# A change to a kernel

A Trainium2 kernel in Tile for eight cores. Each change is traced through the code before it is run; then its result is given, and at the end why.

## The reference

~~~python
import numpy as np
import jax
import jax.numpy as jnp
def _softmax(x, axis=-1):
    return jax.nn.softmax(x, axis=axis)
def _gelu(x):
    return jax.nn.gelu(x, approximate=True)
def _silu(x):
    return jax.nn.silu(x)
def _sigmoid(x):
    return jax.nn.sigmoid(x)
def _layernorm(x, axis=-1, eps=1e-05):
    m = jnp.mean(x, axis=axis, keepdims=True)
    v = jnp.var(x, axis=axis, keepdims=True)
    return (x - m) / jnp.sqrt(v + eps)
def _scatter_add(tgt, idx, src, axis=0):
    return tgt.at[idx].add(src)
def _segment_sum(src, seg, n):
    return jax.ops.segment_sum(src, seg, n)
kernel_name = 'mk_seq_preln_d1_jaxref_r8_780300'
def setup_float32(seed: int=0):
    np.random.seed(seed)
    _w = jnp.asarray
    def _L0_attn_setup():
        import jax, jax.numpy as jnp
        import numpy as np
        NUM_HEADS = 16
        def _l2_normalize_complex(z):
            n = jnp.sqrt(jnp.sum(jnp.abs(z) ** 2, axis=-1, keepdims=True))
            return z / n
        key = jax.random.key(0)
        k1, k2, k3, k4 = jax.random.split(key, 4)
        B, S, D = (4, 512, 256)
        scale = 1.0 / np.sqrt(D)
        return {'x': jax.random.normal(k1, (B, S, D), dtype=jnp.float32), 'W_q': jax.random.normal(k2, (D, D), dtype=jnp.float32) * scale, 'W_kv': jax.random.normal(k3, (D, D), dtype=jnp.float32) * scale, 'W_o': jax.random.normal(k4, (D, D), dtype=jnp.float32) * scale}
    _L0_attn_in = _L0_attn_setup()
    def _L0_ffn_setup():
        import jax, jax.numpy as jnp
        import numpy as np
        B_, S, D = (2, 256, 256)
        F_ = 1024
        R = 16
        H = 16
        HD = D // H
        MOD_SCALE = 0.1
        EPS = 1e-06
        def _rmsnorm(x, w):
            v = jnp.mean(x * x, axis=-1, keepdims=True)
            return x * jax.lax.rsqrt(v + EPS) * w
        def _attention(x, Wq, Wk, Wv, Wo):
            b, s, d = x.shape
            q = (x @ Wq.T).reshape(b, s, H, HD)
            k = (x @ Wk.T).reshape(b, s, H, HD)
            v = (x @ Wv.T).reshape(b, s, H, HD)
            scores = jnp.einsum('bqhd,bkhd->bhqk', q, k) / np.sqrt(HD).astype(np.float32)
            causal = jnp.tril(jnp.ones((s, s), bool))
            scores = jnp.where(causal, scores, jnp.finfo(scores.dtype).min)
            probs = jax.nn.softmax(scores, axis=-1)
            out = jnp.einsum('bhqk,bkhd->bqhd', probs, v).reshape(b, s, d)
            return out @ Wo.T
        key = jax.random.key(0)
        ks = jax.random.split(key, 12)
        sd = 0.02
        return {'hidden_states': jax.random.normal(ks[0], (B_, S, D), jnp.float32), 'ln1_w': jnp.ones((D,), jnp.float32), 'ln2_w': jnp.ones((D,), jnp.float32), 'Wq': jax.random.normal(ks[1], (D, D), jnp.float32) * sd, 'Wk': jax.random.normal(ks[2], (D, D), jnp.float32) * sd, 'Wv': jax.random.normal(ks[3], (D, D), jnp.float32) * sd, 'Wo': jax.random.normal(ks[4], (D, D), jnp.float32) * sd, 'A': jax.random.normal(ks[5], (D, R), jnp.float32) * (0.01 / np.sqrt(D)), 'B': jax.random.normal(ks[6], (R, F_), jnp.float32) * (0.01 / np.sqrt(R)), 'W_in_base': jax.random.normal(ks[7], (F_, D), jnp.float32) * sd, 'W_up_base': jax.random.normal(ks[8], (F_, D), jnp.float32) * sd, 'W_down': jax.random.normal(ks[9], (D, F_), jnp.float32) * sd}
    _L0_ffn_in = _L0_ffn_setup()
    _d = {'L0_attn_x': _L0_attn_in['x'], 'L0_attn_W_q': _L0_attn_in['W_q'], 'L0_attn_W_kv': _L0_attn_in['W_kv'], 'L0_attn_W_o': _L0_attn_in['W_o'], 'L0_ffn_ln1_w': _L0_ffn_in['ln1_w'], 'L0_ffn_ln2_w': _L0_ffn_in['ln2_w'], 'L0_ffn_Wq': _L0_ffn_in['Wq'], 'L0_ffn_Wk': _L0_ffn_in['Wk'], 'L0_ffn_Wv': _L0_ffn_in['Wv'], 'L0_ffn_Wo': _L0_ffn_in['Wo'], 'L0_ffn_A': _L0_ffn_in['A'], 'L0_ffn_B': _L0_ffn_in['B'], 'L0_ffn_W_in_base': _L0_ffn_in['W_in_base'], 'L0_ffn_W_up_base': _L0_ffn_in['W_up_base'], 'L0_ffn_W_down': _L0_ffn_in['W_down']}
    _x0 = _d['L0_attn_x']
    _d['L0_attn_x'] = jax.random.normal(jax.random.fold_in(jax.random.key(0), 1), (1, 1024, 256), dtype=_x0.dtype)
    del _x0
    return _d
def reference_float32(L0_attn_x, L0_attn_W_q, L0_attn_W_kv, L0_attn_W_o, L0_ffn_ln1_w, L0_ffn_ln2_w, L0_ffn_Wq, L0_ffn_Wk, L0_ffn_Wv, L0_ffn_Wo, L0_ffn_A, L0_ffn_B, L0_ffn_W_in_base, L0_ffn_W_up_base, L0_ffn_W_down):
    def _L0_attn_ref(x, W_q, W_kv, W_o):
        import jax, jax.numpy as jnp
        import numpy as np
        NUM_HEADS = 16
        def _l2_normalize_complex(z):
            n = jnp.sqrt(jnp.sum(jnp.abs(z) ** 2, axis=-1, keepdims=True))
            return z / n
        B, S, D = x.shape
        H = NUM_HEADS
        hd = D // H
        q = (x @ W_q.T).reshape(B, S, H, hd)
        kv = (x @ W_kv.T).reshape(B, S, H, hd)
        qf = jnp.fft.fft(q, axis=-1)
        kvf = jnp.fft.fft(kv, axis=-1)
        qf = _l2_normalize_complex(qf)
        kvf = _l2_normalize_complex(kvf)
        kvf = jnp.cumsum(kvf, axis=1)
        qv = qf * kvf
        values_hat = jnp.fft.ifft(qv, axis=-1).real.astype(x.dtype)
        values_hat = values_hat.reshape(B, S, D)
        return values_hat @ W_o.T
    def _L0_ffn_ref(hidden_states, ln1_w, ln2_w, Wq, Wk, Wv, Wo, A, B, W_in_base, W_up_base, W_down):
        import jax, jax.numpy as jnp
        import numpy as np
        B_, S, D = (2, 256, 256)
        F_ = 1024
        R = 16
        H = 16
        HD = D // H
        MOD_SCALE = 0.1
        EPS = 1e-06
        def _rmsnorm(x, w):
            v = jnp.mean(x * x, axis=-1, keepdims=True)
            return x * jax.lax.rsqrt(v + EPS) * w
        def _attention(x, Wq, Wk, Wv, Wo):
            b, s, d = x.shape
            q = (x @ Wq.T).reshape(b, s, H, HD)
            k = (x @ Wk.T).reshape(b, s, H, HD)
            v = (x @ Wv.T).reshape(b, s, H, HD)
            scores = jnp.einsum('bqhd,bkhd->bhqk', q, k) / np.sqrt(HD).astype(np.float32)
            causal = jnp.tril(jnp.ones((s, s), bool))
            scores = jnp.where(causal, scores, jnp.finfo(scores.dtype).min)
            probs = jax.nn.softmax(scores, axis=-1)
            out = jnp.einsum('bhqk,bkhd->bqhd', probs, v).reshape(b, s, d)
            return out @ Wo.T
        residual = hidden_states
        x = _rmsnorm(hidden_states, ln1_w)
        attn = _attention(x, Wq, Wk, Wv, Wo)
        mod = MOD_SCALE * jnp.tanh(attn @ A)
        h = _rmsnorm(residual, ln2_w)
        gate_pre = h @ W_in_base.T + mod * (h @ A) @ B
        gate = jax.nn.silu(gate_pre)
        up = h @ W_up_base.T
        mlp_out = gate * up @ W_down.T
        return residual + mlp_out
    x = L0_attn_x
    x = x + _L0_attn_ref(_layernorm(x, axis=-1), L0_attn_W_q, L0_attn_W_kv, L0_attn_W_o)
    x = x + _L0_ffn_ref(_layernorm(x, axis=-1), L0_ffn_ln1_w, L0_ffn_ln2_w, L0_ffn_Wq, L0_ffn_Wk, L0_ffn_Wv, L0_ffn_Wo, L0_ffn_A, L0_ffn_B, L0_ffn_W_in_base, L0_ffn_W_up_base, L0_ffn_W_down)
    return x
_drawn_inputs = setup_float32
def setup_float32(seed=0):
    import zlib
    import numpy as np
    out = dict(_drawn_inputs(seed))
    spreads = {'L0_ffn_ln1_w': (1.0, 0.6), 'L0_ffn_ln2_w': (1.0, 0.6)}
    factors = {'L0_ffn_Wq': 64.0,
     'L0_ffn_Wk': 64.0,
     'L0_ffn_Wv': 64.0,
     'L0_ffn_Wo': 64.0,
     'L0_ffn_A': 64.0,
     'L0_ffn_B': 64.0,
     'L0_ffn_W_in_base': 3.098,
     'L0_ffn_W_up_base': 3.048,
     'L0_ffn_W_down': 3.063}
    for name, (base, spread) in spreads.items():
        noise = np.random.default_rng([zlib.crc32(name.encode()), seed]).standard_normal(out[name].shape)
        drawn = base * np.exp(spread * noise) if base else spread * noise
        out[name] = jnp.asarray(drawn.astype(out[name].dtype))
    for name, factor in factors.items():
        out[name] = (out[name] * factor).astype(out[name].dtype)
    return out
def setup_inputs():
    return {k: jnp.asarray(v).astype(jnp.bfloat16) for k, v in setup_float32(0).items()}
def reference(**inputs):
    out = reference_float32(**{k: v.astype(jnp.float32) for k, v in inputs.items()})
    return jax.tree.map(lambda v: v.astype(jnp.bfloat16), out)
~~~

## The kernel

This version passes the check below.

~~~python
import numpy as np
import ml_dtypes
from concourse import mybir
import concourse.bass as bass
from concourse.replica_groups import CoreAddress, get_dma_mask_from_physical, logical_to_physical_core_id
AF = mybir.ActivationFunctionType
AL = mybir.AluOpType
AX = mybir.AxisListType
BF = mybir.dt.bfloat16
F32 = mybir.dt.float32
EN = mybir.EngineType
NEG = -1.0e30
ONES2 = 1.0019378662109375
ALL8 = ("core_a", "core_b", "hbm")
PLAN = '''
N00*4 N01*3 N00 N01 N00 N01*2 N11 R00 N11 R01 N11*2 R11 N10*4 M01 M00 R10 N20 E00a N20 S010*3 N20 S010 N20 S010*3
M11 R20 X010 S000*2 N21 S000*5 E11a N21*3 X000 M10 R21 S111*3 E10a S111*3 N31 S101*2 X111 S101 N31 S101*3 N31*2 P00
P01 R31 X101 M20 N30 S110*4 E20a N30*3 X110 S201 S211 S201 S211 S201 S211 R30 S201 S211 S201 S211 N40 X201 N40*2
S210 N40 S210*3 X211 P11 R40 M30 X210 S100 N41 S100*3 E30a S200 N41 S200 N41*2 S200 X100 S200 N50 S310 R41 S310*3
N50*2 N51 X200 S301 N51*2 S301*3 P10 R50 X310 M40 N60 S311*4 E40a N60*2 X301 N61 S300*3 N61 S300 N61 X311 P21 R60
X300 P20 M50 S411 S400 S411 S400 S411 S400 E50a S400 S410*2 X411 S410*2 P30 X400 M60 S401 S510 S401 S510 S401 X410
S510 E60d S510 S500 S510*2 S500*5 S600 S610 X401 S600 S610 S600 S610 X500 S600 S610 S600 S610 P31 P41 P40 H00 U10 n0
G00a U11 X600 T10 P51 T11 V10a P50 P61 P60 T00 W10a n1 T01 U00 W00d U01 V00d
'''.split()
def input_shard_spec():
    return {"L0_attn_x": (None, ALL8, None)}
def _constants():
    j = np.arange(8)
    d = np.arange(16)
    c = np.cos(2 * np.pi * np.outer(d, j) / 16)
    s = np.sin(2 * np.pi * np.outer(d, j) / 16)
    alt = (-1.0) ** d
    dre, dim = c / 4.0, -s / 4.0
    dim[:, 0] = alt / 4.0
    ga1, ga2, gb = c / 8.0, -c / 8.0, -s / 8.0
    ga1[:, 0] = 1.0 / 16
    ga2[:, 0] = alt / 16
    gb[:, 0] = 0.0
    e8 = np.eye(8)
    dft = np.concatenate([np.kron(e8, dre), np.kron(e8, dim)], 1)
    inv = np.concatenate([np.kron(e8, ga1), np.kron(e8, ga2), np.kron(e8, gb)], 1)
    w = np.array([1.0] + [2.0] * 7)
    ss = np.kron(np.eye(16), np.outer(w, np.ones(8)))
    ident = np.eye(128)
    i = np.arange(128)
    mask = np.where(i[None, :] <= i[:, None], 0.0, NEG)
    def halves(m):
        h = m.reshape(2, 64, 128).transpose(1, 0, 2).reshape(64, 256)
        return np.concatenate([h, h], 0)
    idh, mkh = halves(ident), halves(mask)
    for p in (63, 127):
        idh[p, 128:192], idh[p, 192:256] = 1.0, 0.0
        mkh[p, 192:256] = NEG
    bdm = (i[:, None] // 16 == np.arange(8)[None, :]).astype(float)
    crit = np.concatenate([dft, ident, ss], 1)
    rest = np.concatenate([inv, idh, mkh, bdm], 1)
    cen = np.concatenate([np.eye(256) - 1.0 / 256, np.full((256, 1), 1.0 / 256)], 1)
    sgn = np.concatenate([np.full((256,), -1.0), [1.0]])
    cen = np.concatenate([cen[:128], cen[128:], np.broadcast_to(sgn, (128, 257))], 1)
    before = (np.arange(8)[None, :] < np.arange(8)[:, None]).astype(np.float32)
    before = np.ascontiguousarray(np.broadcast_to(before[:, None, :], (8, 128, 8)))
    return crit.astype(ml_dtypes.bfloat16), rest.astype(ml_dtypes.bfloat16), cen.astype(ml_dtypes.bfloat16), before
def kernel(tc, ins, outs):
    nc = tc.nc
    out = outs[0]
    crit_np, rest_np, cen_np, before_np = _constants()
    crit_d = nc.inline_tensor(crit_np, name="c_crit")
    rest_d = nc.inline_tensor(rest_np, name="c_rest")
    cen_d = nc.inline_tensor(cen_np, name="c_cen")
    before_d = nc.inline_tensor(before_np, name="c_before")
    groups = [list(range(8))]
    mm = nc.tensor.matmul
    with tc.sbuf_pool(name="sb", bufs=1) as sb, tc.psum_pool(name="ps", bufs=1) as ps:
        uid = [0]
        def psum(tag, shape, dt=F32):
            uid[0] += 1
            return ps.tile(shape, dt, name=f"{tag}{uid[0]}", tag=tag, bufs={"nat": 2, "st": 3, "o": 1}[tag])
        def act(o, i, func, **kw):
            nc.scalar.activation(out=o, in_=i, func=func, **kw)
        def evac(eng, o, i):
            if eng == "a":
                act(o, i, AF.Copy)
            else:
                nc.vector.tensor_copy(out=o, in_=i)
        def sbt(name, shape, dt=BF):
            return sb.tile(shape, dt, name=name)
        x_sb = sbt("x_sb", [128, 256])
        crit = sbt("crit", [128, 384])
        rest = sbt("rest", [128, 712])
        cen = sbt("cen", [128, 771])
        wq1 = sbt("wq1", [128, 2, 256])
        wkv1 = sbt("wkv1", [128, 2, 256])
        wo1 = sbt("wo1", [128, 2, 256])
        before = sbt("before", [128, 8], F32)
        lnw = sbt("lnw", [128, 4])
        lnf = sbt("lnf", [128, 4], F32)
        wqk = sbt("wqk", [128, 4, 256])
        wv = sbt("wv", [128, 2, 256])
        woa = sbt("woa", [128, 2, 256])
        amat = sbt("amat", [128, 2, 16])
        bmat = sbt("bmat", [16, 1024])
        win = sbt("win", [128, 8, 256])
        wup = sbt("wup", [128, 8, 256])
        wdn = sbt("wdn", [128, 2, 1024])
        tot_all = sbt("tot_all", [128, 8, 2], F32)
        qk = sbt("qk", [128, 2, 8, 128])
        vall = sbt("vall", [128, 8, 34])
        mod_all = sbt("mod_all", [128, 8, 16])
        out_all = sbt("out_all", [128, 8, 256])
        wz = sbt("wz", [128, 128])
        eps = sbt("eps", [128, 2], F32)
        ones = sbt("ones", [128, 128], F32)
        mxt = [sbt(f"mxt{i}", [128, 3, 128]) for i in range(3)]
        dft, ident, ssw = crit[:, 0:128], crit[:, 128:256], crit[:, 256:384]
        inv = rest[:, 0:192]
        idh = rest[:, 192:448].rearrange("p (a b) -> p a b", a=2)
        mkh = rest[:, 448:704].rearrange("p (a b) -> p a b", a=2)
        bdm = rest[:, 704:712]
        order = tc.manual_schedule(engines={EN.PE, EN.Activation, EN.DVE, EN.Pool, EN.SP})
        coll = tc.collective(
            replica_groups=groups,
            shared_outs=[tot_all[:], qk[:], vall[:], mod_all[:], out_all[:]],
            sems=7,
        )
        with order:
            nc.scalar.preload_act_table_set("natural_log_exp_and_others")
            nc.sync.dma_start(out=x_sb[:], in_=ins["L0_attn_x"][0, :, :])
            nc.sync.dma_start(out=crit[:], in_=crit_d[:, :])
            nc.sync.dma_start(out=wkv1[:], in_=ins["L0_attn_W_kv"][:, :].rearrange("(b p) i -> p b i", p=128))
            nc.sync.dma_start(out=wq1[:], in_=ins["L0_attn_W_q"][:, :].rearrange("(b p) i -> p b i", p=128))
            nc.sync.dma_start(out=wo1[:], in_=ins["L0_attn_W_o"][:, :].rearrange("(b p) i -> p b i", p=128))
            nc.sync.dma_start(out=cen[:], in_=cen_d[:, :])
            nc.sync.dma_start(out=rest[:], in_=rest_d[:, :])
            nc.vector.memset(wz[:].bitcast(F32), 0.0)
            nc.vector.memset(eps[:, 0:1], 1e-5)
            nc.vector.memset(eps[:, 1:2], 1e-11)
            nc.vector.memset(qk[:, 0].rearrange("p a b -> p (a b)").bitcast(F32), 0.0)
            nc.gpsimd.memset(qk[:, 1].rearrange("p a b -> p (a b)").bitcast(F32), ONES2)
            nc.gpsimd.memset(vall[:].rearrange("p a b -> p (a b)").bitcast(F32), ONES2)
            for t in mxt:
                nc.gpsimd.memset(t[:].rearrange("p a b -> p (a b)").bitcast(F32), 0.0)
            nc.vector.memset(ones[:], 1.0)
            for n, key in enumerate(("L0_ffn_Wq", "L0_ffn_Wk")):
                nc.sync.dma_start(out=wqk[:, 2 * n:2 * n + 2, :], in_=ins[key][:, :].rearrange("(b p) i -> p b i", p=128))
            nc.sync.dma_start(out=wv[:], in_=ins["L0_ffn_Wv"][:, :].rearrange("(b p) i -> p b i", p=128))
            nc.sync.dma_start(out=woa[:], in_=ins["L0_ffn_Wo"][:, :].rearrange("(b p) i -> p b i", p=128))
            pid = nc.sync.partition_id()
            nc.sync.dma_start(out=before[:], in_=before_d[bass.ds(pid, 1), :, :].rearrange("a p r -> (a p) r"))
            src = ins["L0_ffn_W_in_base"][:, :].rearrange("(b p) i -> p b i", p=128)
            for h in range(2):
                nc.sync.dma_start(out=win[:, 2 * h:2 * h + 2, :], in_=src[:, 2 * h:2 * h + 2, :])
            nc.gpsimd.dma_start(out=amat[:], in_=ins["L0_ffn_A"][:, :].rearrange("(b p) i -> p b i", p=128))
            with nc.allow_non_contiguous_dma(reason="small strided parameter loads"):
                nc.gpsimd.dma_start(out=lnw[:, 0:2], in_=ins["L0_ffn_ln1_w"][:].rearrange("(b p) -> p b", p=128))
                nc.gpsimd.dma_start(out=lnw[:, 2:4], in_=ins["L0_ffn_ln2_w"][:].rearrange("(b p) -> p b", p=128))
        with coll as cc, tc.manual_schedule(engines={EN.PE, EN.Activation, EN.DVE, EN.Pool, EN.SP}):
            st6 = sbt("st6", [128, 6], F32)
            mv = sbt("mv", [128, 2], F32)
            rs = sbt("rs", [128, 1], F32)
            xl = sbt("xl", [128, 256])
            nc.vector.bn_stats(out=st6[:], in_=x_sb[:])
            nc.vector.bn_aggr(out=mv[:], in_=st6[:])
            act(rs[:], mv[:, 1:2], AF.Ln, bias=eps[:, 0:1])
            act(rs[:], rs[:], AF.Exp, scale=-0.5)
            nc.vector.tensor_scalar(out=xl[:], in0=x_sb[:], scalar1=mv[:, 0:1], scalar2=rs[:], op0=AL.subtract, op1=AL.mult)
            dmean = sbt("dmean", [128, 2, 128])
            nc.gpsimd.tensor_scalar(out=dmean[:, 0], in0=ident, scalar1=mv[:, 0:1], scalar2=None, op0=AL.mult)
            dm32 = sbt("dm32", [128, 128], F32)
            nc.gpsimd.tensor_scalar(out=dm32[:], in0=ident, scalar1=mv[:, 0:1], scalar2=None, op0=AL.mult)
            nc.gpsimd.tensor_tensor(out=dmean[:, 1], in0=dm32[:], in1=dmean[:, 0], op=AL.subtract)
            wf = sbt("wf", [128, 2, 2, 2, 128])
            xt = sbt("xt", [128, 2, 128])
            ob = psum("o", [128, 512])
            def warm(n, dst=None):
                d = psum("st", [128, 128])[:] if dst is None else dst
                for _ in range(n):
                    mm(d, lhsT=wz[:], rhs=wz[:], start=True, stop=True)
            def fold(n, w):
                for ib in range(2):
                    p = psum("st", [128, 2, 128])
                    for o in range(2):
                        mm(p[:, :, 64 * o:64 * o + 64], lhsT=w[:, o, ib * 128:(ib + 1) * 128],
                           rhs=dft.rearrange("p (c f) -> p c f", c=2), start=True, stop=True)
                    evac("ad"[ib], wf[:, n, ib], p[:])
            def spectra(n):
                p = psum("nat", [128, 2, 128])[:]
                for c in range(2):
                    for ib in range(2):
                        mm(p[:, c, :], lhsT=wf[:, n, ib, c, :], rhs=xt[:, ib, :], start=ib == 0, stop=ib == 1)
                sq = sbt(f"sq{n}", [128, 2, 128])
                act(sq[:], p, AF.Square)
                return p, sq
            def norms(n, sq):
                s_p = psum("st", [128, 128])
                for c in range(2):
                    mm(s_p[:], lhsT=ssw, rhs=sq[:, c], start=c == 0, stop=c == 1)
                r = sbt(f"rn{n}", [128, 128], F32)
                act(r[:], s_p[:], AF.Ln)
                act(r[:], r[:], AF.Exp, scale=-0.5)
                return r
            warm(22)
            fold(0, wkv1)
            xt_p = psum("nat", [128, 2, 128], BF)
            for b in range(2):
                nc.tensor.transpose(xt_p[:, b, :], xl[:, b * 128:(b + 1) * 128], ident)
            nc.vector.tensor_copy(out=xt[:], in_=xt_p[:])
            fold(1, wq1)
            spk, sqk = spectra(0)
            spq, sqq = spectra(1)
            wot = sbt("wot", [128, 2, 257])
            def wotr(vb):
                p = psum("st", [128, 257])
                for o in range(2):
                    mm(p[:], lhsT=wo1[:, o, vb * 128:(vb + 1) * 128], rhs=cen[:, 257 * o:257 * o + 257], start=o == 0, stop=o == 1)
                nc.vector.tensor_copy(out=wot[:, vb], in_=p[:])
            wotr(0)
            rk = norms(0, sqk)
            wotr(1)
            wof = sbt("wof", [128, 3, 257])
            def wofold(m):
                p = psum("st", [128, 257])
                for vb in range(2):
                    mm(p[64 * vb:64 * vb + 64, :], lhsT=inv[:, 64 * m:64 * m + 64], rhs=wot[:, vb, :], start=True, stop=True)
                return p
            rq = norms(1, sqq)
            kn = sbt("kn", [128, 2, 128], F32)
            tot = sbt("tot", [128, 2], F32)
            for c in range(2):
                nc.vector.tensor_tensor_reduce(out=kn[:, c, :], in0=spk[:, c, :], in1=rk[:], scale=1.0, scalar=0.0,
                                               op0=AL.mult, op1=AL.add, accum_out=tot[:, c:c + 1])
            cc.remote_dma_broadcast_einops(tot_all[:], tot[:], remote_sem=cc.sems[0], repeat="R p c -> S p R c")
            cc.wait_inc(cc.sems[0], 16, acquire=[tot_all[:]])
            nc.gpsimd.tensor_copy(out=lnf[:], in_=lnw[:])
            nc.gpsimd.dma_start(out=bmat[:], in_=ins["L0_ffn_B"][:, :])
            nc.vector.memset(win[0:1, 4, 0:1], 0.0)
            src = ins["L0_ffn_W_in_base"][:, :].rearrange("(b p) i -> p b i", p=128)
            for h in range(2, 4):
                nc.sync.dma_start(out=win[:, 2 * h:2 * h + 2, :], in_=src[:, 2 * h:2 * h + 2, :])
            src = ins["L0_ffn_W_up_base"][:, :].rearrange("(b p) i -> p b i", p=128)
            for h in range(4):
                nc.sync.dma_start(out=wup[:, 2 * h:2 * h + 2, :], in_=src[:, 2 * h:2 * h + 2, :])
            src = ins["L0_ffn_W_down"][:, :].rearrange("(b p) i -> p b i", p=128)
            for b in range(2):
                for h in range(2):
                    nc.sync.dma_start(out=wdn[:, b, 512 * h:512 * h + 512], in_=src[:, b, 512 * h:512 * h + 512])
            w0 = wofold(0)
            act(wof[:, 0], w0[:], AF.Copy)
            w1 = wofold(1)
            act(wof[:, 1], w1[:], AF.Copy)
            w2 = wofold(2)
            act(wof[:, 2], w2[:], AF.Copy)
            x1_p = ob[:, 0:257]
            for z in range(2):
                mm(x1_p, lhsT=dmean[:, z], rhs=cen[:, 514:771], start=z == 0, stop=False)
            mm(x1_p[:, 0:256], lhsT=ident, rhs=x_sb[:], start=False, stop=False)
            qn = sbt("qn", [128, 2, 128], F32)
            kc = sbt("kc", [128, 2, 128], F32)
            def scan(c):
                nc.vector.tensor_tensor_scan(out=kc[:, c, :], data0=ones[:], data1=kn[:, c, :], initial=0.0, op0=AL.mult, op1=AL.add)
            scan(0)
            nc.vector.tensor_tensor(out=qn[:], in0=spq, in1=rq[:, None, :].to_broadcast([128, 2, 128]), op=AL.mult)
            scan(1)
            m_p = psum("st", [128, 2, 16])
            for vb in range(2):
                for o in range(2):
                    mm(m_p[:, vb, :], lhsT=woa[:, o, vb * 128:(vb + 1) * 128], rhs=amat[:, o, :], start=o == 0, stop=o == 1)
            m_sb = sbt("m_sb", [128, 2, 16])
            act(m_sb[:], m_p[:], AF.Copy)
            bd = sbt("bd", [128, 2, 8, 16])
            for vb in range(2):
                nc.gpsimd.tensor_tensor(out=bd[:, vb], in0=m_sb[:, vb:vb + 1, :].to_broadcast([128, 8, 16]),
                                        in1=bdm[:, :, None].to_broadcast([128, 8, 16]), op=AL.mult)
            wqkt = sbt("wqkt", [128, 2, 2, 2, 128])
            for n in range(2):
                tp = psum("st", [128, 2, 256], BF)
                for ib in range(2):
                    for vb in range(2):
                        nc.tensor.transpose(tp[:, ib, vb * 128:(vb + 1) * 128], wqk[:, 2 * n + vb, ib * 128:(ib + 1) * 128], ident)
                for ib in range(2):
                    evac("a", wqkt[:, n, ib].rearrange("p b (s d) -> p b s d", s=8), tp[:, ib].rearrange("p (s b d) -> p b s d", s=8, b=2))
            wint = sbt("wint", [128, 2, 1024])
            wupt = sbt("wupt", [128, 2, 1024])
            wdnt = sbt("wdnt", [128, 8, 256])
            def wtr(dst, src, ib, hf, eng, tag="st", at=0):
                tp = psum(tag, [128, 4, 128], BF) if isinstance(tag, str) else tag[:, 4 * at:4 * at + 4]
                for f in range(4):
                    nc.tensor.transpose(tp[:, f, :], src[:, 4 * hf + f, ib * 128:(ib + 1) * 128], ident)
                pair = dst[:, ib, 512 * hf:512 * hf + 512].rearrange("p (f c) -> p f c", f=4), tp[:, 0:4]
                if eng:
                    evac(eng, *pair)
                return pair
            w10 = wtr(wint, win, 1, 0, None)
            pm = sbt("pm", [128, 2, 8], F32)
            pref = sbt("pref", [128, 2], F32)
            for c in range(2):
                nc.vector.tensor_tensor_reduce(out=pm[:, c, :], in0=tot_all[:, :, c], in1=before[:], scale=1.0, scalar=0.0,
                                               op0=AL.mult, op1=AL.add, accum_out=pref[:, c:c + 1])
            pr = sbt("pr", [128, 2, 2, 128])
            for c in range(2):
                nc.vector.scalar_tensor_tensor(out=pr[:, c], in0=kc[:, c:c + 1, :].to_broadcast([128, 2, 128]), scalar=pref[:, c:c + 1],
                                               in1=qn[:], op0=AL.add, op1=AL.mult)
            evac("d", *w10)
            terms = [(0, 0, 0), (0, 1, 2), (1, 0, 2), (1, 1, 1)]
            for n, (kcix, qix, m) in enumerate(terms):
                mm(x1_p, lhsT=pr[:, kcix, qix, :], rhs=wof[:, m, :], start=False, stop=n == 3)
            rs2 = sbt("rs2", [128, 3], F32)
            junk = sbt("junk", [128, 256])
            act(junk[:], x1_p[:, 0:256], AF.Square, accum_out=rs2[:, 2:3])
            act(rs2[:, 0:1], rs2[:, 2:3], AF.Ln, scale=(1.0 + 1e-6) / 256, bias=eps[:, 1:2])
            act(rs2[:, 0:1], rs2[:, 0:1], AF.Exp, scale=-0.5)
            wtr(wint, win, 0, 0, "d")
            wvt_p = psum("st", [128, 2, 256])
            for ib in range(2):
                for vb in range(2):
                    mm(wvt_p[:, ib, vb * 128:(vb + 1) * 128], lhsT=wv[:, vb, ib * 128:(ib + 1) * 128],
                       rhs=bd[:, vb].rearrange("p h c -> p (h c)"), start=True, stop=True)
            wvt = sbt("wvt", [128, 2, 256])
            act(wvt[:], wvt_p[:], AF.Copy)
            wtr(wint, win, 0, 1, "a")
            tw = psum("nat", [128, 8, 128], BF)
            wa = [wtr(wint, win, 1, 1, None, tw, 0), wtr(wupt, wup, 0, 0, None, tw, 1)]
            for w in wa:
                evac("a", *w)
            u = sbt("u", [128, 256])
            ut1 = sbt("ut1", [128, 2, 128])
            ut2 = sbt("ut2", [128, 2, 128])
            ut_p = []
            for b in range(2):
                sl = slice(b * 128, (b + 1) * 128)
                nc.vector.tensor_scalar(out=u[:, sl], in0=x1_p[:, sl], scalar1=rs2[:, 0:1], scalar2=None, op0=AL.mult)
                ut_p.append(psum("st", [128, 128], BF))
                nc.tensor.transpose(ut_p[b][:], u[:, sl], ident)
            for b in range(2):
                nc.vector.tensor_scalar(out=ut1[:, b], in0=ut_p[b][:], scalar1=lnf[:, b:b + 1], scalar2=None, op0=AL.mult)
            qk_s = [sbt(f"qk_s{b}", [128, 2, 128]) for b in range(2)]
            qk_p = [psum(t, [128, 2, 128]) for t in ("nat", "st")]
            for ib in range(2):
                for b in range(2):
                    for n in range(2):
                        mm(qk_p[b][:, n, :], lhsT=wqkt[:, n, ib, b, :], rhs=ut1[:, ib, :], start=ib == 0 and n == 0, stop=ib == 1 and n == 1)
            for b in range(2):
                evac("da"[b], qk_s[b][:], qk_p[b][:])
            v_p = psum("nat", [128, 256])
            for ib in range(2):
                mm(v_p[:], lhsT=ut1[:, ib, :], rhs=wvt[:, ib, :], start=ib == 0, stop=ib == 1)
            v_s = sbt("v_s", [128, 256])
            act(v_s[:], v_p[:], AF.Copy)
            for b in range(2):
                nc.vector.tensor_scalar(out=ut2[:, b], in0=ut_p[b][:], scalar1=lnf[:, 2 + b:3 + b], scalar2=None, op0=AL.mult)
            tw = psum("nat", [128, 8, 128], BF)
            wd = [wtr(wupt, wup, 1, hf, None, tw, hf) for hf in range(2)]
            for w in wd:
                evac("d", *w)
            for b in range(2):
                cc.remote_dma_broadcast_einops(qk[64 * b:64 * b + 16], qk_s[b][:], remote_sem=cc.sems[1], rearrange="R (S d) g t -> S d g R t")
            cc.remote_dma_broadcast_einops(vall[:, :, 1:33], v_s[:], remote_sem=cc.sems[2], rearrange="R t (S f) -> S t R f")
            cc.wait_inc(cc.sems[1], 32, acquire=[qk[:]])
            cc.wait_inc(cc.sems[2], 16, acquire=[vall[:]])
            act(rs2[:, 1:2], rs2[:, 2:3], AF.Ln, scale=1.0 / 256, bias=eps[:, 0:1])
            act(rs2[:, 1:2], rs2[:, 1:2], AF.Exp, scale=-0.5)
            r1 = sbt("r1", [128, 2], F32)
            nc.gpsimd.tensor_scalar(out=r1[:, 0:1], in0=rs2[:, 1:2], scalar1=1.0, scalar2=None, op0=AL.add)
            nc.vector.tensor_copy(out=r1[:, 1:2], in_=x1_p[:, 256:257])
            res = sbt("res", [128, 256], F32)
            wtr(wupt, wup, 0, 1, "a")
            act(res[:], x1_p[:, 0:256], AF.Identity, scale=r1[:, 0:1], bias=r1[:, 1:2])
            res2 = sbt("res2", [128, 2, 256])
            nc.gpsimd.tensor_copy(out=res2[:, 0], in_=res[:])
            nc.gpsimd.tensor_tensor(out=res2[:, 1], in0=res[:], in1=res2[:, 0], op=AL.subtract)
            units = ((0, 1), (7,), (6,), (5,), (4,), (3,), (2,))
            blocks = [[(j, qt, kt) for j, qt in enumerate(un) for kt in range(qt + 1)] for un in units]
            o_f = ob[:, 0:272].rearrange("p (q c) -> p q c", q=8)
            pt = [sbt(f"pt{i}", [128, 2, 8, 128]) for i in range(3)]
            qm = [sbt(f"qm{i}", [128, 3, 128]) for i in range(3)]
            pts, qms = {}, {}
            od = ob[:, 384:512]
            SPLIT = (1,)
            def rows(h):
                return slice(64 * h, 64 * h + 64)
            def diag(p, r, c, natural):
                ops = []
                for z in range(2):
                    k = slice(64 * z, 64 * z + 64)
                    w, x = (idh[r, z, :], mkh[r, z, k]) if natural else (mkh[r, z, :], idh[r, z, k])
                    ops.append(lambda z=z, w=w, x=x: mm(p[:, c + 64 * z:c + 64 * z + 64], lhsT=w, rhs=x, start=False, stop=z == 1))
                return ops
            def fill(i, h, p):
                r = rows(h)
                ops, red, c = [], [], 0
                for j, qt in enumerate(units[i]):
                    nk, base, k = qt + 1, c, 0
                    while k < nk:
                        n = min(nk - k, 4 - (c // 128) % 4)
                        ops.append(lambda c=c, n=n, k=k, qt=qt, nk=nk: mm(
                            p[:, c:c + 128 * n], lhsT=qk[r, 0, qt, :], rhs=qk[r, 1, k:k + n, :], start=True, stop=k + n != nk))
                        c += 128 * n
                        k += n
                    ops += diag(p, r, c - 128, True)
                    red.append((j, base, c))
                return ops, red
            def scores(i, h, bl, p):
                r = rows(h)
                ops = []
                for s, (j, qt, kt) in enumerate(bl):
                    ops.append(lambda s=s, j=j, qt=qt, kt=kt: mm(p[:, 128 * s:128 * s + 128], lhsT=qk[r, 1, kt, :], rhs=qm[i % 3][r, j, :], start=True, stop=kt != qt))
                    if kt == qt:
                        ops += diag(p, r, 128 * s, False)
                return ops
            joint = (0, 5, 6)
            todo, tiles, reds = {}, {}, {}
            def step_N(i, h):
                key = ("N", i, h)
                if key not in todo:
                    if i in joint:
                        if ("n", i) not in tiles:
                            tiles["n", i] = psum("nat", [128, 2, 512])
                        p = tiles["n", i][:, h]
                    else:
                        p = tiles["n", i, h] = psum("nat", [128, 1024])
                    todo[key], reds[i] = fill(i, h, p)
                todo[key].pop(0)()
            def step_R(i, k):
                for j, c0, c1 in reds[i]:
                    if i not in joint:
                        nc.vector.tensor_reduce(out=mxt[i % 3][:, j, 32 + 64 * k:33 + 64 * k], in_=tiles["n", i, k][:, c0:c1], axis=AX.X, op=AL.max, negate=True)
                    elif j == k:
                        nc.vector.tensor_reduce(out=mxt[i % 3][:, j, 32:128:64], in_=tiles["n", i][:, :, c0:c1], axis=AX.X, op=AL.max, negate=True)
            def step_M(i, k):
                un = units[i]
                if i in SPLIT:
                    r = rows(k)
                    for w, x in ((mxt[i % 3][:, 0, r], ident), (ident[:, r], qk[:, 0, un[0], :])):
                        mm(od[r, :], lhsT=w, rhs=x, start=x is ident, stop=x is not ident)
                    return
                if ("m", i) not in tiles:
                    tiles["m", i] = od.rearrange("p (a b) -> p a b", a=1) if len(un) == 1 else psum("st", [128, 4, 128])
                p, j = tiles["m", i], len(un) - 1 - k
                mm(p[:, j], lhsT=mxt[i % 3][:, j, :], rhs=ident, start=True, stop=False)
                mm(p[:, j], lhsT=ident, rhs=qk[:, 0, un[j], :], start=False, stop=True)
            def step_E(i, k, eng):
                if i in SPLIT:
                    evac(eng, qm[i % 3][rows(k), 0, :], od[rows(k), :])
                else:
                    n = len(units[i])
                    evac(eng, qm[i % 3][:, 0:n], tiles["m", i][:, 0:n])
            def step_S(i, h, half):
                key = ("S", i, h, half)
                if key not in todo:
                    if i in joint and i:
                        if ("s", i) not in tiles:
                            tiles["s", i] = psum("nat", [128, 2, 4, 128])
                        todo[key] = scores(i, h, blocks[i], tiles["s", i][:, h].rearrange("p s q -> p (s q)"))
                    else:
                        p = tiles[i, h, half] = psum("st", [128, 512])
                        todo[key] = scores(i, h, blocks[i][4 * half:4 * half + 4], p)
                todo[key].pop(0)()
            def step_X(i, h, half):
                if i in joint and i:
                    n = len(blocks[i])
                    act(pt[i % 3][:, :, 0:n, :], tiles["s", i][:, :, 0:n], AF.Exp, scale=0.25)
                else:
                    n = len(blocks[i][4 * half:4 * half + 4])
                    act(pt[i % 3][:, h, 4 * half:4 * half + n, :], tiles[i, h, half][:].rearrange("p (s q) -> p s q", s=4)[:, 0:n], AF.Exp, scale=0.25)
            def step_P(i, h):
                if units[i][0] in (2, 3) and "last" not in tiles:
                    tiles["last"] = psum("st", [128, 2, 34])
                for s, (j, qt, kt) in enumerate(blocks[i]):
                    o = tiles["last"][:, qt - 2] if qt in (2, 3) else o_f[:, qt - 2 * (qt > 3)]
                    mm(o[:, 17 * h:17 * h + 17], lhsT=pt[i % 3][:, h, s, :], rhs=vall[:, kt, 17 * h:17 * h + 17], start=kt == 0, stop=kt == qt)
            ups = sbt("ups", [128, 8, 128])
            def proj(d, w, hf, stop, fbs=range(4)):
                for fb in fbs:
                    for ib in range(2):
                        c = 512 * hf + 128 * fb
                        mm(d[:, fb, :], lhsT=w[:, ib, c:c + 128], rhs=ut2[:, ib, :],
                           start=fb == 0 and ib == 0, stop=stop and fb == 3 and ib == 1)
            def step_U(hf, k):
                if k == 0:
                    tiles["u", hf] = psum("st", [128, 4, 128])
                proj(tiles["u", hf], wupt, hf, True, range(2 * k, 2 * k + 2))
            def step_V(hf, _, eng):
                evac(eng, ups[:, 4 * hf:4 * hf + 4], tiles["u", hf][:])
            def step_T(q, k):
                if k == 0:
                    tiles["t", q] = psum("nat", [128, 4, 256], BF)
                for f in range(2 * k, 2 * k + 2):
                    for o in range(2):
                        fb = 4 * q + f
                        nc.tensor.transpose(tiles["t", q][:, f, o * 128:(o + 1) * 128], wdn[:, o, fb * 128:(fb + 1) * 128], ident)
            def step_W(q, _, eng):
                evac(eng, wdnt[:, 4 * q:4 * q + 4, :], tiles["t", q][:])
            gate = []
            def GATE(hf):
                gate.append(psum("st", [128, 4, 128]))
                proj(gate[hf], wint, hf, False)
            rl = sbt("rl", [128, 8, 2], F32)
            on = sbt("on", [128, 8, 2, 16], F32)
            md = sbt("md", [128, 8, 16])
            def norm(o, q0, q1, parts):
                nc.vector.reciprocal(out=rl[:, q0:q1], in_=o[:, :, 0:34:33])
                nc.vector.tensor_tensor(out=on[:, q0:q1], in0=o[:, :, 1:33].rearrange("p q (h c) -> p q h c", h=2),
                                        in1=rl[:, q0:q1, :, None].to_broadcast([128, q1 - q0, 2, 16]), op=AL.mult)
                for d, p0, p1 in parts:
                    nc.vector.tensor_tensor(out=md[:, d:d + p1 - p0], in0=on[:, p0:p1, 0], in1=on[:, p0:p1, 1], op=AL.add)
            hat = sbt("hat", [16, 128], F32)
            def step_H(_, k):
                tiles["h"] = psum("st", [16, 128])
                for ib in range(2):
                    mm(tiles["h"][:], lhsT=amat[:, ib, :], rhs=ut2[:, ib, :], start=ib == 0, stop=ib == 1)
            def step_G(_, k, eng):
                if eng == "a":
                    act(hat[:], tiles["h"][:], AF.Copy, scale=0.1)
                else:
                    nc.vector.tensor_scalar(out=hat[:], in0=tiles["h"][:], scalar1=0.1, scalar2=None, op0=AL.mult)
            def step_n(k):
                if k == 0:
                    norm(o_f[:, 0:6], 0, 6, ((0, 0, 2), (4, 2, 6)))
                else:
                    norm(tiles["last"], 6, 8, ((2, 6, 8),))
            steps = dict(N=step_N, R=step_R, M=step_M, E=step_E, S=step_S, X=step_X, P=step_P, U=step_U, V=step_V, T=step_T, W=step_W, H=step_H, G=step_G, n=step_n)
            for word in PLAN:
                word, _, times = word.partition("*")
                for _ in range(int(times or 1)):
                    steps[word[0]](*(int(c) if c.isdigit() else c for c in word[1:]))
            nc.scalar.preload_act_table_set("silu_and_others")
            cc.remote_dma_broadcast_einops(mod_all[:], md[:], remote_sem=cc.sems[3], rearrange="R p S c -> S p R c")
            cc.wait_inc(cc.sems[3], 16, acquire=[mod_all[:]])
            GATE(0)
            GATE(1)
            mod_p = psum("nat", [16, 2, 512])
            for r in range(8):
                for z in range(2):
                    k = slice(64 * z, 64 * z + 64)
                    mm(mod_p[:, z, 0:64], lhsT=mod_all[k, r, :], rhs=ident[k, k], start=r == 0, stop=r == 7)
            th = sbt("th", [16, 2, 64], F32)
            act(th[:], mod_p[:, :, 0:64], AF.Tanh)
            warm(6, od)
            m2 = sbt("m2", [16, 128])
            nc.vector.tensor_tensor(out=m2[:], in0=th[:].rearrange("p a b -> p (a b)"), in1=hat[:], op=AL.mult)
            gs = sbt("gs", [128, 8, 128])
            gu = sbt("gu", [128, 8, 128])
            y_p = ob[:, 0:256]
            for fb in range(8):
                mm(gate[fb // 4][:, fb % 4, :], lhsT=bmat[:, fb * 128:(fb + 1) * 128], rhs=m2[:], start=False, stop=fb % 4 == 3)
            warm(4, od)
            for z in range(2):
                mm(y_p, lhsT=ident, rhs=res2[:, z], start=z == 0, stop=False)
            for k in range(4):
                sl = slice(2 * k, 2 * k + 2)
                act(gs[:, sl], gate[k // 2][:, 2 * (k % 2):2 * (k % 2) + 2], AF.Silu)
                nc.vector.tensor_tensor(out=gu[:, sl], in0=gs[:, sl], in1=ups[:, sl], op=AL.mult)
                for fb in range(2 * k, 2 * k + 2):
                    mm(y_p, lhsT=gu[:, fb, :], rhs=wdnt[:, fb, :], start=False, stop=fb == 7)
            y = sbt("y", [128, 256])
            act(y[:], y_p, AF.Copy)
            parts = ((1, 3), (3, 6), (6, 8))
            for arm in tc.SwitchCoreId([EN.Pool, EN.SP]):
                rank = arm.logical % 8
                me = logical_to_physical_core_id(arm.logical, arm.node_id_4)
                root = logical_to_physical_core_id(arm.logical - rank, arm.node_id_4)
                dst = CoreAddress.from_physical(root)
                mask = get_dma_mask_from_physical(me, root)
                if rank == 0:
                    rows8 = out[0, :, :].rearrange("(r p) f -> p r f", r=8, p=128)
                    nc.sync.dma_start(out=rows8[:, 0, :], in_=y[:])
                    for n, (r0, r1) in enumerate(parts):
                        total = 0
                        for r in range(r0, r1):
                            src = logical_to_physical_core_id(arm.logical + r, arm.node_id_4)
                            total += bin(get_dma_mask_from_physical(src, root)).count("1")
                        cc.wait_inc(cc.sems[4 + n], total, acquire=[out_all[:, r0:r1, :]])
                        nc.sync.dma_start(out=rows8[:, r0:r1, :], in_=out_all[:, r0:r1, :])
                else:
                    part = next(n for n, (r0, r1) in enumerate(parts) if r0 <= rank < r1)
                    cc.remote_dma(out_all[:, rank, :], y[:], remote_sem=cc.sems[4 + part], pid=dst.pnc, routing_id=dst.rid, dma_engine_mask=mask)
~~~

## The check

Each version is built for the chip and then run in the instruction-level simulator with its race detector on. The run must end, and the outputs must be finite and agree with the reference within bounds. A version can fail by a data race, a semaphore race, a deadlock, NaN or inf, wrong values, a read of memory that it has not written, or a refusal by the build. The simulator fills memory that was never written with NaN and refuses most reads of bytes that still belong to an earlier tile. Tile gives a tile its slot at its first write; tiles of one tag take their slots in the order in which the code first writes them, while other ready work may be reordered; a deadlock over slots is found when the kernel is built.

## Change 1, to the kernel above

~~~diff
--- before.py
+++ after.py
@@ -13,14 +13,14 @@
 ONES2 = 1.0019378662109375
 ALL8 = ("core_a", "core_b", "hbm")
 PLAN = '''
-N00*4 N01*3 N00 N01 N00 N01*2 N11 R00 N11 R01 N11*2 R11 N10*4 M01 M00 R10 N20 E00a N20 S010*3 N20 S010 N20 S010*3
-M11 R20 X010 S000*2 N21 S000*5 E11a N21*3 X000 M10 R21 S111*3 E10a S111*3 N31 S101*2 X111 S101 N31 S101*3 N31*2 P00
-P01 R31 X101 M20 N30 S110*4 E20a N30*3 X110 S201 S211 S201 S211 S201 S211 R30 S201 S211 S201 S211 N40 X201 N40*2
-S210 N40 S210*3 X211 P11 R40 M30 X210 S100 N41 S100*3 E30a S200 N41 S200 N41*2 S200 X100 S200 N50 S310 R41 S310*3
-N50*2 N51 X200 S301 N51*2 S301*3 P10 R50 X310 M40 N60 S311*4 E40a N60*2 X301 N61 S300*3 N61 S300 N61 X311 P21 R60
-X300 P20 M50 S411 S400 S411 S400 S411 S400 E50a S400 S410*2 X411 S410*2 P30 X400 M60 S401 S510 S401 S510 S401 X410
-S510 E60d S510 S500 S510*2 S500*5 S600 S610 X401 S600 S610 S600 S610 X500 S600 S610 S600 S610 P31 P41 P40 H00 U10 n0
-G00a U11 X600 T10 P51 T11 V10a P50 P61 P60 T00 W10a n1 T01 U00 W00d U01 V00d
+N00*3 N01 N00 N01*2 N00 N01 N00 N01*2 N11 R00 N11 R01 N11*2 R11 N10*4 M01 M00 R10 N20 E00a N20 S010*3 N20 S010 N20
+S010*3 M11 R20 X010 S000*2 N21 S000*5 E11a N21*3 X000 M10 R21 S110*3 N30 E10a S110 S111*2 N30 S111 X110 S111 N30*2
+S111*2 P01 P00 S101 R30 S101 X111 S101*2 N31 S101*2 S100 N31 S100*2 N31 X101 S100 N31 M20 R31 N40 E20a X100 N40 S210
+N40 S210 N40 S200 S210 S200 S210 S200 R40 S200 X210 N41 S201*5 N41*3 M30 X200 R41 P10 S211 N50 S211*2 E30a S211*2
+N50*2 X201 N51 S301*4 N51 X211 N51 M40 R50 S311 N60 S311 X301 S311*2 N60*2 S310 E40a S310*2 X311 S310 N61 S400*2
+X310 N61*2 S400*2 S300*3 R60 S300 P20 X400 M50 H00 X300 P11 G00d P21 M60 S401*3 S410*2 E50a E60d S410*2 S411 X401
+S411*2 S500 S510 S500 S510 X410 S500 S510 S500 S510 S500 S510 S500 S510 S600 S610 S600 S610 S600 S610 S600 S610 X411
+S600 S610 P40 X500 P30 P31 U00 P41 U01 X600 n0 U10 P51 P50 T10 V00a P61 P60 U11 n1 T11 V10a T00 W10d T01 W00d
 '''.split()
 def input_shard_spec():
     return {"L0_attn_x": (None, ALL8, None)}
~~~

### Trace

1. Hunk 1 alters only `PLAN`. It moves N/S/X/P/M/E/R words between tags "nat" (2 slots of 2 banks), "st" (3 slots of 1 bank) and "o" (`ob`: `o_f`, `od`). It also brings `H00` and its evacuation forward, and changes `G00a` to `G00d`, `V00d` to `V00a`, `W10a` to `W10d`. No tile shape, semaphore or index expression changes.

2. Does every step still pop exactly its list? `todo[key].pop(0)()` fails on an empty list and loses matmuls on a short count. `fill` gives unit 0 six ops (qt 0: 1+2, qt 1: 1+2), units 1 to 4 four each (2+2), units 5 and 6 three each. New plan: N00 is 3+1+1+1=6, N01 is 1+2+1+2=6, N11 is 1+1+2=4, N10 is 4, N20 four, N21 1+3, N30 1+1+2, N31 four, N40 four, N41 1+3, N50 1+2, N51 three, N60 1+2, N61 1+2. All match.

3. Scores: unit 0 has 3 blocks and 4 diagonal ops, so 7. S010 is 3+1+3, S000 is 2+5. Unit 1 halves need 4 and 6: S110 3+1, S100 1+2+1, S111 2+1+1+2, S101 1+1+2+2. Unit 2 needs 4 and 5: S210 four, S200 four, S201 five, S211 1+2+2. Unit 3 needs 4 and 4: S301 4, S311 1+1+2, S310 1+2+1, S300 3+1. Unit 4 needs 4 and 3: S400 2+2, S410 2+2, S401 3, S411 1+2. S500/S510 need 6 and have 6; S600/S610 need 5 and have 5. The counts close.

4. "nat" slots: does a first write come before the last read of the tile two earlier? Order: n0, n1h1, n1h0, n2h0, n2h1, n3h0, n3h1, n4h0, n4h1, n5, n6, s5, s6, t1, t0, `mod_p`. N10 follows R00 and R01; N20 follows R11; N21 follows R10; N30 follows R20; N31 follows R21; N40 follows R30; N41 follows R31; N50 follows R40; N60 follows R41; S500 follows R50; S600 follows R60; T10 follows X500; T00 follows X600; `mod_p` follows W10d. No cycle over "nat".

5. "st" slots, three deep: m0, S010, S000, S110, S111, S101, S100, S210, S200, S201, S211, S301, S311, S310, S400, S300, h, S401, S410, S411, u0, u1, "last", then the two gates. It is enough that for each the reader of the tile three back stands earlier. S110 has E00a, S111 has X010, S101 has X000, S100 has X110, S210 has X111, S200 has X101, S201 has X100, S211 has X210, S301 has X200, S311 has X201, S310 has X211, S400 has X301, S300 has X311, H00 has X310, S401 has X400, S410 has X300, S411 has G00d, U00 has X401, U10 has X410, P51 has X411, the gates have V00a and V10a. All stand earlier in the plan, so no deadlock is seen.

6. `pt[i % 3]`: could an X overwrite probabilities not yet used? X400 writes `pt[1][:, 0, 0:4]` before P11, but P11 reads h=1 and P10 came earlier; X410 follows P11. X500 follows P20 and P21. X600 follows P30 and P31. X310 follows P00 and P01. The half index `h` closes the one close case.

7. `mxt[i % 3]` and `qm[i % 3]`: R30 follows M01/M00; R40 follows M11/M10; R50 follows M20; R60 follows M30. E30a follows the last S0 use, E40a the last S1 use, E50a the last S211, E60d the last S300. These buffers hold.

8. `od` is a single bank region shared by M steps: is every M followed by its own E before the next M? From `step_M`: `tiles["m", i] = od.rearrange("p (a b) -> p a b", a=1) if len(un) == 1 else psum("st", [128, 4, 128])`. Units 5 `(3,)` and 6 `(2,)` have length 1 and are not in `SPLIT = (1,)`, so both views are `od`, the same 128 columns of `ob`.
M11 then E11a, M10 then E10a, M20 then E20a, M30 then E30a, M40 then E40a are paired. The end reads `M50 H00 X300 P11 G00d P21 M60 S401*3 S410*2 E50a E60d`. M60 comes between M50 and E50a. Before, it read `M50 ... E50a ... M60 ... E60d`.

9. What happens at M60? Its first matmul has `start=True` on `p[:, 0]`, so it overwrites all 128 columns of `od` on 128 partitions. E50a then does `evac(eng, qm[5 % 3][:, 0:1], tiles["m", 5][:, 0:1])` and reads M60's result. The accesses are in one tile and ordered by code order: M50 and M60 both on PE, E50a after M60 as a read after write. So nothing races and nothing blocks; `qm[2]` simply receives query tile 2 with its negated maxima. E60d copies the same values into `qm[0]`, which is right for unit 6.

10. Consequence for unit 5: S500/S510 compute `lhsT=qk[r, 1, kt, :], rhs=qm[2][r, 0, :]` for kt 0 to 3, with queries of tile 2. The subtracted maxima are those of R60, taken over causal keys of tiles 0 to 2 only. Keys of tile 2 beyond the diagonal, and the unmasked keys of tile 3, can exceed that maximum; the mask is applied only at kt=3.

11. How large is the excess? Wq and Wk have deviation 0.02*64 = 1.28 over 256 inputs of unit RMS, scaled by ln1_w with mean square about 2, so q and k have deviation near 29. A 16-term product is near 3400, times 0.25 near 840. A new maximum among up to 255 extra keys typically leads by tens to hundreds, and it arises in a sizable share of rows. fp32 exp overflows above about 88, so `act(pt[2]..., AF.Exp, scale=0.25)` gives inf. P50/P51 then put inf (or inf minus inf) in "last"; `reciprocal` of an infinite sum gives 0, and inf*0 in `norm` is NaN, which goes through `md`, `mod_all` and tanh to the output.

12. Remaining places. n0 follows P0 to P4 in both halves; n1 follows P50/P51/P60/P61. `G00d` is a VectorE read of PSUM into SBUF fp32, legal. H00 needs `amat` and `ut2`, both written earlier. P groups in `ob` begin and finish within one step, as do M groups, so no `has_written` bits are cleared in an open group; the Trainium skill's PSUM page says the clear covers bits, not data. S500 and S510 use different row halves but separate banks.

13. Weighing: one certain fault, E50a reading `od` after M60. It is the same on every schedule and involves no unordered access, no stale slot and no cycle. The result would at least be wrong for query tile 3; with these score sizes exp overflows, so inf and then NaN are expected first. Finite wrong values are the second possibility.

Verdict before the run: it produces NaN or inf (chance of passing: 2 in 100).

### Result

The version produced NaN or inf.

~~~text
concourse.bass_interp.WorkerFailure: Worker process crashed during simulation: 1 (exit code 1), 2 (exit code 1), 3 (exit code 1), 4 (exit code 1), 5 (exit code 1), 6 (exit code 1), 7 (exit code 1), 8 (exit code 1)
Worker 1 raised bass_rust.NonfiniteError: dt.float32@nat63_719_set:[[1024, 128], [1, 1024]]_acted has 89 nonfinite elements, 0.067901611328125%
(The other workers' errors are in this exception's `raised`, and on stderr.)
~~~

## Trying a fix

Step 9 found it: M60 overwrites `od` before E50a copies it. Counting the `psum` calls makes nat63 the tile of S500/S510, so the 89 nonfinite elements come from the Exp of X500, as step 11 foresaw. E50a must stand before M60.

~~~diff
--- before.py
+++ after.py
@@ -19,5 +19,5 @@
 N40 S210 N40 S200 S210 S200 S210 S200 R40 S200 X210 N41 S201*5 N41*3 M30 X200 R41 P10 S211 N50 S211*2 E30a S211*2
 N50*2 X201 N51 S301*4 N51 X211 N51 M40 R50 S311 N60 S311 X301 S311*2 N60*2 S310 E40a S310*2 X311 S310 N61 S400*2
-X310 N61*2 S400*2 S300*3 R60 S300 P20 X400 M50 H00 X300 P11 G00d P21 M60 S401*3 S410*2 E50a E60d S410*2 S411 X401
+X310 N61*2 S400*2 S300*3 R60 S300 P20 X400 M50 H00 X300 P11 G00d P21 E50a M60 S401*3 S410*2 E60d S410*2 S411 X401
 S411*2 S500 S510 S500 S510 X410 S500 S510 S500 S510 S500 S510 S500 S510 S600 S610 S600 S610 S600 S610 S600 S610 X411
 S600 S610 P40 X500 P30 P31 U00 P41 U01 X600 n0 U10 P51 P50 T10 V00a P61 P60 U11 n1 T11 V10a T00 W10d T01 W00d
~~~

E50a now reads M50's result, and M60's first write waits for that read. qm[2] is free, since the last S211 stands earlier, and no count or slot order changes. The ScalarE order X300, E50a, X401 closes no cycle, because M50 precedes E50a. The other pairs of M and E are intact. The remaining risk is a later fault that the early stop hid; steps 4 to 8 and 12 leave little room for one. Chance of passing: 94 in 100.

The patched version passed the check.

The run confirms that E50a before M60 is enough for the check; the patched version was not run on a chip. The patch cures the fault: `qm[2]` again receives query tile 3. M60, and the PE words after it, now wait for the copy of E50a. Moving M60 back, to between E50a and E60d, would mend it as well by the same rule; no run tested that.

## Why change 1 failed

The rule comes from `step_M`: a unit of length 1 takes no fresh tile, only the view `od.rearrange("p (a b) -> p a b", a=1) if len(un) == 1`. Tile therefore has no slot to hold back, and orders the accesses to `od` as the code writes them. The order of the words in `PLAN` decides which unit's result an E step copies. In the first kernel M50, E50a, M60, E60d stood in that order and protected the region.

A chip would be harmed too (not run): by the code, the wrong queries stand in `qm[2]` whatever any checker does.

The trace in hindsight. The forecast of the trace was right. Steps 8 and 9 decided it, and the patched version, which moves only E50a, bears them out.

Step 11 is false in "up to 255 extra keys". Row q gains 127 − q later keys of tile 2 and q + 1 unmasked keys of tile 3, so 128 for every row. The overflow argument survives this.

Step 11's magnitudes rest on an estimate of the score spread; the nonfinite elements at X500 settle that overflow does occur. Its later path through `reciprocal` and `norm` to NaN was not run, because the simulator stopped at the activation. The recounted steps 2, 4 and 5 agree with the code. Step 1 is loose in "between tags": the words change their order, U, V, T, W and n words among them, but no step changes the tag of its tile.

To carry over. When a plan of steps is reordered, check each step that writes a fixed region rather than a fresh tile: every step that reads its result must stand before the next step that overwrites that region, since an ordered overwrite raises neither a race nor a stale read.
